# A change to a kernel

A Trainium2 kernel in raw Bass. Each change is traced through the code before it is run; then its result is given, and at the end why.

## The inputs

From the reference program:

~~~python
kernel_name = 'mk_adaln_attn_ffn_d1_seqx_r8_6bf23b'
~~~

The reference program's inputs, by name, type and shape:

~~~text
x: float32 [2, 512, 128]
cond_8: float32 [2, 8]
L0_cond_W_up: float32 [8, 256, 128]
L0_cond_b_up: float32 [8, 256]
L0_cond_W_gate: float32 [8, 256, 128]
L0_cond_b_gate: float32 [8, 256]
L0_cond_W_down: float32 [8, 128, 256]
L0_cond_b_down: float32 [8, 128]
L0_attn_Wq: float32 [128, 128]
L0_attn_bq: float32 [128]
L0_attn_Wk: float32 [128, 128]
L0_attn_bk: float32 [128]
L0_attn_Wv: float32 [128, 128]
L0_attn_bv: float32 [128]
L0_attn_Wo: float32 [128, 128]
L0_attn_bo: float32 [128]
L0_attn_conv_w: float32 [16, 16, 3]
L0_attn_conv_b: float32 [16]
L0_cond2_W_base: float32 [128, 128]
L0_cond2_b_base: float32 [128]
L0_cond2_As: float32 [8, 16, 128]
L0_cond2_Bs: float32 [8, 128, 16]
L0_ffn_wg: float32 [128, 8]
L0_ffn_w1: float32 [8, 128, 512]
L0_ffn_b1: float32 [8, 512]
L0_ffn_w2: float32 [8, 512, 128]
L0_ffn_b2: float32 [8, 128]
~~~

## The kernel

This version passes the check below. Parts that the changes do not touch are left out, as marked.

~~~python
import numpy as np
import concourse.bass as bass
from concourse import mybir
from contextlib import ExitStack
B, S, C = 2, 512, 128
H, DH, TAPS = 16, 8, 3
E, HE, HID = 8, 256, 512
T = B * S
NT = T // 128
QT = S // 128
G = 4
NG = H // G
U = G * QT
RING = 8
AHEAD = 4
CAP = T // E
VW = 32
NJ = HID // 128
BQ, BK, BO, BB, CW = 0, 1, 2, 3, 4
CB = CW + H * TAPS
B1 = CB + H
WG = B1 + E * NJ
LW = WG + E
BV = LW + B
NCOLS = BV + C
WU, WGT, WD, EB = 0, HE, 2 * HE, 2 * HE + 2 * C
EW = EB + 5
ID, TRI, IO8, IP, IOTA = 0, 128, 256, 264, 272
NCONST = IOTA + E * CAP
def build(nc, cond, wexp, xT, wqkvo, lora, cols, b2row, w1, w2, consts, out):
    f32, f32r = mybir.dt.float32, mybir.dt.float32r
    u32 = mybir.dt.uint32
    ALU, ACT, AX = mybir.AluOpType, mybir.ActivationFunctionType, mybir.AxisListType
    with ExitStack() as ctx:
        def sb(name, shape, dt=f32):
            return ctx.enter_context(nc.sbuf_tensor(name, shape, dt))
        def sem(name):
            return ctx.enter_context(nc.semaphore(name))
        banks = [ctx.enter_context(nc.psum_tensor(n, [128, 512], f32))
                 for n in ("sc0", "sc1", "sc2", "sc3", "tp0", "tp1", "pvbank", "misc")]
        SC, TP, PV, MISC = banks[0:4], banks[4:6], banks[6], banks[7]
# ... lines 42 to 46 left out
        xTs = sb("xTs", [128, T])
        wq = sb("wq", [128, 4, 128])
        lo_w = sb("lo_w", [128, 3, 128])
        bs = sb("bs", [128, B, 128])
        weff = sb("weff", [128, B, 128])
        col = sb("col", [128, NCOLS])
# ... lines 53 to 55 left out
        cst = sb("cst", [128, NCONST])
        ones = sb("ones", [128, 128])
        ident, tri = cst[:, ID:ID + 128], cst[:, TRI:TRI + 128]
        RAW = sb("RAW", [128, NG, S])
# ... lines 60 to 63 left out
        V = sb("V", [128, B, QT, H, DH])
        Vst = sb("Vst", [128, QT, G, VW])
# ... lines 66 to 74 left out
        Pb = sb("Pb", [128, RING, S])
        PT = sb("PT", [128, G, QT, S])
        rec = sb("rec", [128, QT, H])
        O = sb("O", [128, QT, C])
        OT = sb("OT", [128, S])
        x1T = sb("x1T", [128, S])
        X1 = sb("X1", [128, NT, C])
        zT = sb("zT", [128, S])
        Zh = sb("Zh", [128, NT, C], f32r)
        Zl = sb("Zl", [128, NT, C], f32r)
        lg = sb("lg", [128, QT, E])
        es = sb("es", [128, QT, E])
        eq = sb("eq", [128, QT, E])
        mask = sb("mask", [128, NT, E])
        r1 = sb("r1", [128, 8, QT])
        slot = sb("slot", [128, NT])
        gval = sb("gval", [128, NT])
        diag = OT[:, :].rearrange("p (q t) -> p q t", q=QT)
        SR = sb("SR", [128, T])
        D = sb("D", [128, NT, T], f32r)
# ... lines 95 to 100 left out
        DT = flat[:, 0:1024]
        HT = [flat[:, 1024 + 512 * i:1536 + 512 * i].rearrange("p (j s) -> p j s", j=NJ) for i in range(2)]
        CT = flat[:, 2048:3072]
        OUT = flat[:, 3072:4096].rearrange("p (t m) -> p t m", t=NT)
# ... lines 105 to 137 left out
            def fetch_taps(hd, o, n):
                src = col[:, CW + TAPS * o:CW + TAPS * (o + 1)] if isinstance(o, int) else \
                    col[:, bass.ds(CW + TAPS * o, TAPS)]
                pool.wait_ge(s["d"], hd)
                pool.tensor_copy(cwS[:, n, :], src).then_inc(s["cw"], 1)
            def low_half(hd, n):
                pool.wait_ge(s["cw"], hd + 3)
                pool.wait_ge(s["hi"], hd + 1)
                pool.tensor_tensor(Kl[:, n, :], kc[:, :], Kh[:, n, :].bitcast(f32), ALU.subtract)\
                    .then_inc(s["lo"], 1)
            def outer_taps(hd, b, n):
                pool.tensor_scalar(ta[:, :], Kp[:, b, 0:S], cwS[:, n, 0:1], 1.0, ALU.mult, ALU.mult)\
                    .then_inc(s["ac"], 1)
                pool.tensor_scalar(tc_[:, :], Kp[:, b, 2:S + 2], cwS[:, n, 2:3], 1.0, ALU.mult, ALU.mult)\
                    .then_inc(s["ac"], 1)
                pool.wait_ge(s["ac"], 2 * hd + 2)
                if not isinstance(hd, int) or hd >= 2:
                    pool.wait_ge(s["kc"], hd - 1)
                pool.tensor_tensor(td[:, n, :], ta[:, :], tc_[:, :], ALU.add).then_inc(s["d"], 1)
# ... lines 157 to 167 left out
            def group(b, g):
                for j in range(G):
                    hd = H * b + G * g + j
                    o = G * g + j + 4
                    over = isinstance(g, int) and o >= H
                    if isinstance(g, int) and hd + 4 >= B * H:
                        if hd + 2 < B * H:
                            pool.wait_ge(s["hi"], hd + 3)
                            pool.tensor_tensor(Kl[:, j % 2, :], kc[:, :], Kh[:, j % 2, :].bitcast(f32),
                                               ALU.subtract).then_inc(s["lo"], 1)
                        continue
                    fetch_taps(hd + 4, o - H if over else o, j % 2)
                    low_half(hd + 2, j % 2)
                    outer_taps(hd + 4, b + 1 if over else b, j % 2)
# ... lines 182 to 186 left out
        def _(act):
# ... lines 188 to 191 left out
            def high_first(hd):
                act.wait_ge(s["kc"], hd + 1)
                act.activation(Kh[:, hd, :], kc[:, :], ACT.Copy).then_inc(s["hi"], 1)
# ... lines 195 to 212 left out
            high_first(1)
            def high_half(hd, n):
                act.wait_ge(s["kc"], hd + 1)
                act.wait_ge(s["sc"], QT * (hd - 1))
                act.activation(Kh[:, n, :], kc[:, :], ACT.Copy).then_inc(s["hi"], 1)
            def exp(n, k):
                act.wait_ge(s["mx"], n + 2)
                act.activation(Pb[:, k, :], Pb[:, k, :], ACT.Exp, bias=nbias[:, k:k + 1], scale=-1.0)\
                    .then_inc(s["ex"], 1)
            def stage_values(b, g):
                gi = NG * b + g
                act.wait_ge(s["pv"], gi + 1)
                src = V[:, b, :, bass.ds(G * g, G), :] if not isinstance(g, int) else \
                    V[:, b, :, G * g:G * g + G, :]
                act.activation(Vst[:, :, :, 0:DH], src, ACT.Copy).then_inc(s["vst"], 1)
            def group(b, g):
                n0 = U * (NG * b + g)
                for u in range(U):
                    hd = H * b + G * g + u // QT
                    if u % QT == 0 and (not isinstance(g, int) or hd + 2 < B * H):
                        high_half(hd + 2, (u // QT) % 2)
                    if not isinstance(g, int) or n0 + u + AHEAD < U * NG * B:
                        exp(n0 + u + AHEAD, (u + AHEAD) % RING)
                    if u % 2 == 1:
                        act.wait_ge(s["tp"], n0 + u + 2)
                        act.wait_ge(s["pv"], NG * b + g + 1)
                        act.activation(PT[:, u // QT, :, (u % QT) * 128:(u % QT + 1) * 128],
                                       TP[1][:, :].rearrange("p (k q) -> p k q", k=QT), ACT.Copy)\
                            .then_inc(s["eva"], 1)
                    if u == 2:
                        stage_values(b, g)
# ... lines 244 to 247 left out
            def after(b):
                act.wait_ge(s["o2t"], b + 1)
                act.activation(OT[:, :], MISC[:, :], ACT.Copy).then_inc(s["ote"], 1)
                act.wait_ge(s["xtr"], b + 1)
                act.activation(X1[:, QT * b:QT * (b + 1), :], MISC[:, :].rearrange("p (t m) -> p t m", t=QT),
                               ACT.Copy).then_inc(s["xte"], 1)
                act.wait_ge(s["ztr"], b + 1)
                act.activation(Zh[:, QT * b:QT * (b + 1), :], MISC[:, :].rearrange("p (t m) -> p t m", t=QT),
                               ACT.Copy).then_inc(s["zhi"], 1)
                act.wait_ge(s["nl"], b + 1)
                act.activation(es[:, :, :], lg[:, :, :], ACT.Exp).then_inc(s["nla"], 1)
                act.wait_ge(s["srm"], b + 1)
                act.activation(SR[:, S * b:S * (b + 1)], MISC[:, :], ACT.Copy).then_inc(s["sre"], 1)
            for b in range(B):
                with act.Fori(0, NG - 1) as g:
                    group(b, g)
                group(b, NG - 1)
                after(b)
            act.wait_ge(s["dsp"], 1)
            act.activation(DT[:, 0:512], SC[0][:, :], ACT.Copy).then_inc(s["dtea"], 1)
            for e in range(E):
                if e % 2 == 0:
# ... lines 270 to 272 left out
                    for j in range(NJ):
                        act.activation(HT[0][:, j, :], SC[2][:, j * 128:(j + 1) * 128], ACT.Relu,
                                       bias=col[:, B1 + NJ * e + j:B1 + NJ * e + j + 1]).then_inc(s["heva"], 1)
                act.wait_ge(s["eom"], e + 1)
                act.activation(EOh[:, e, :], TP[e % 2][:, 0:C], ACT.Copy).then_inc(s["eoh"], 1)
# ... lines 278 to 280 left out
        def _(dve):
# ... lines 282 to 303 left out
            def middle_tap(hd, b, o, n):
                at = CW + TAPS * o + 1
                w = col[:, at:at + 1] if isinstance(o, int) else col[:, bass.ds(at, 1)]
                dve.wait_ge(s["d"], hd + 1)
                dve.wait_ge(s["lo"], hd)
                dve.scalar_tensor_tensor(kc[:, :], Kp[:, b, 1:S + 1], w, td[:, n, :], ALU.mult, ALU.add)\
                    .then_inc(s["kc"], 1)
            for b in range(B):
# ... lines 312 to 338 left out
                dve.tensor_tensor(Ql[:, b, :], q32[:, :], Qh[:, b, :].bitcast(f32), ALU.subtract)\
                    .then_inc(s["qlo"], 1)
            def maximum(n, k, o):
                cb = col[:, CB + o:CB + o + 1] if isinstance(o, int) else col[:, bass.ds(CB + o, 1)]
                dve.wait_ge(s["sc"], n + 1)
                dve.tensor_scalar(Pb[:, k, :], SC[k % 4][:, :], cb, None, ALU.subtract, ALU.min,
                                  accum_out=nbias[:, k:k + 1]).then_inc(s["mx"], 1)
            def group(b, g):
                n0 = U * (NG * b + g)
                for u in range(U):
                    m = u + AHEAD
                    go = not isinstance(g, int) or n0 + m < U * NG * B
                    over = isinstance(g, int) and G * g + m // QT >= H
                    if go:
                        maximum(n0 + m, m % RING, G * g + m // QT - (H if over else 0))
                    if u % 2 == 0:
                        dve.wait_ge(s["tp"], n0 + u + 2)
                        dve.wait_ge(s["pv"], NG * b + g + 1)
                        dve.tensor_copy(PT[:, u // QT, :, (u % QT) * 128:(u % QT + 1) * 128],
                                        TP[0][:, :].rearrange("p (k q) -> p k q", k=QT))\
                            .then_inc(s["evd"], 1)
                    hd = H * b + G * g + u // QT
                    if u % QT == 2 and (not isinstance(g, int) or hd + 3 < B * H):
                        nxt = isinstance(g, int) and G * g + u // QT + 3 >= H
                        middle_tap(hd + 3, b + 1 if nxt else b, G * g + u // QT + 3 - (H if nxt else 0),
                                   (u // QT + 1) % 2)
                dve.wait_ge(s["pv"], NG * b + g + 2)
                dst = RAW[:, bass.ds(g, 1), :] if not isinstance(g, int) else RAW[:, g:g + 1, :]
                dve.tensor_copy(dst, PV[:, :].rearrange("p (a q) -> p a q", a=1)).then_inc(s["raw"], 1)
            middle_tap(1, 0, 1, 1)
# ... lines 369 to 371 left out
            def after(b):
                tiles = slice(QT * b, QT * (b + 1))
                for q in range(QT):
                    dve.wait_ge(s["otr"], QT * b + q + 1)
                    t = MISC[:, :].rearrange("p (h w) -> p h w", w=VW)
                    if b:
                        dve.wait_ge(s["o2t"], b)
                    dve.reciprocal(rec[:, q, :], t[:, :, DH]).then_inc(s["rcp"], 1)
                    dve.wait_ge(s["rcp"], QT * b + q + 1)
                    r = rec[:, q, :].rearrange("p (h a) -> p h a", a=1)
                    dve.tensor_tensor(O[:, q, :].rearrange("p (h d) -> p h d", d=DH), t[:, :, 0:DH],
                                      r.broadcast_to([128, H, DH]), ALU.mult).then_inc(s["on"], 1)
                dve.wait_ge(s["wo"], b + 1)
                dve.scalar_tensor_tensor(x1T[:, :], MISC[:, :], col[:, BO:BO + 1], xTs[:, S * b:S * (b + 1)],
                                         ALU.add, ALU.add).then_inc(s["x1"], 1)
                dve.wait_ge(s["zmm"], b + 1)
                dve.tensor_scalar(zT[:, :], MISC[:, :], col[:, BB:BB + 1], None, ALU.add).then_inc(s["zte"], 1)
                dve.wait_ge(s["zhi"], b + 1)
                dve.tensor_tensor(Zl[:, tiles, :], MISC[:, :].rearrange("p (t m) -> p t m", t=QT),
                                  Zh[:, tiles, :].bitcast(f32), ALU.subtract).then_inc(s["zlo"], 1)
                n = [0]
                def step(ins):
                    n[0] += 1
                    ins.then_inc(s["nr"], 1)
                    dve.wait_ge(s["nr"], 14 * b + n[0])
                def over_experts(a):
                    return a.rearrange("p (t a) -> p t a", a=1).broadcast_to([128, QT, E])
                io8 = cst[:, IO8:IO8 + E].rearrange("p (a e) -> p a e", a=1).broadcast_to([128, QT, E])
                lmax, ssum, rs, gmax, idx, pos, keep, s1 = (r1[:, i, :] for i in range(8))
                L = MISC[:, 0:QT * E].rearrange("p (t e) -> p t e", e=E)
                dve.wait_ge(s["lgm"], b + 1)
                step(dve.tensor_reduce(lmax, L, AX.X, ALU.max))
                dve.tensor_tensor(lg[:, :, :], L, over_experts(lmax), ALU.subtract).then_inc(s["nl"], 1)
                dve.wait_ge(s["nla"], b + 1)
                step(dve.tensor_reduce(ssum, es[:, :, :], AX.X, ALU.add))
                step(dve.reciprocal(rs, ssum))
                step(dve.tensor_tensor(es[:, :, :], es[:, :, :], over_experts(rs), ALU.mult))
                step(dve.tensor_reduce(gmax, es[:, :, :], AX.X, ALU.max))
                step(dve.tensor_tensor(eq[:, :, :], es[:, :, :], over_experts(gmax), ALU.is_equal))
                step(dve.scalar_tensor_tensor(eq[:, :, :], eq[:, :, :], -float(E), io8, ALU.mult, ALU.add))
                step(dve.tensor_reduce(idx, eq[:, :, :], AX.X, ALU.min))
                step(dve.tensor_scalar(s1, idx, float(E), None, ALU.add))
                dve.tensor_tensor(mask[:, tiles, :], io8, over_experts(s1), ALU.is_equal).then_inc(s["msk"], 1)
                dve.wait_ge(s["cum"], b + 1)
                cum = MISC[:, 64:64 + QT * E].rearrange("p (t e) -> p t e", e=E)
                step(dve.tensor_tensor(eq[:, :, :], cum, mask[:, tiles, :], ALU.mult))
                step(dve.tensor_reduce(pos, eq[:, :, :], AX.X, ALU.add))
                step(dve.tensor_scalar(keep, pos, float(CAP), None, ALU.is_le))
                dve.tensor_tensor(gval[:, tiles], gmax, keep, ALU.mult).then_inc(s["rt"], 1)
                step(dve.scalar_tensor_tensor(s1, idx, float(CAP), pos, ALU.mult, ALU.add))
                step(dve.tensor_tensor(s1, s1, keep, ALU.mult))
                dve.tensor_scalar(slot[:, tiles], s1, -1.0, None, ALU.add).then_inc(s["slt"], 1)
                dve.wait_ge(s["slt"], b + 1)
                if b:
                    dve.wait_ge(s["srm"], b)
                for q in range(QT):
                    dve.tensor_scalar(diag[:, q, :], ident, slot[:, QT * b + q:QT * b + q + 1], None, ALU.mult)\
                        .then_inc(s["dg"], 1)
                for q in range(QT):
                    t = QT * b + q
                    dve.tensor_scalar(D[:, t, :], cst[:, IOTA:IOTA + T], slot[:, t:t + 1], None, ALU.is_equal)\
                        .then_inc(s["disp0"], 1)
            for b in range(B):
                with dve.Fori(0, NG - 1) as g:
                    group(b, g)
                group(b, NG - 1)
                if b == 0:
                    dve.wait_ge(s["cst"], 16)
                after(b)
            dve.wait_ge(s["dsp"], 2)
            dve.tensor_copy(DT[:, 512:1024], SC[1][:, :]).then_inc(s["dted"], 1)
            dve.wait_ge(s["sre"], B)
            def spread(e):
                dve.tensor_scalar(D[:, e, :], SR[:, :], cst[:, IP + e:IP + e + 1], None, ALU.is_equal)\
                    .then_inc(s["dt2"], 1)
# ... lines 447 to 467 left out
        def _(pe):
# ... lines 469 to 509 left out
            def scores(n, hd, b, u):
                k, q = u % 4, u % QT
                qh, ql = Qh[:, b, q * 128:(q + 1) * 128], Ql[:, b, q * 128:(q + 1) * 128]
                h2 = (u // QT) % 2
                if q == 0:
                    pe.wait_ge(s["hi"], hd + 1)
                    pe.wait_ge(s["lo"], hd + 1)
                pe.wait_ge(s["mx"], n - 2)
                pe.matmul(SC[k][:, :], ql, Kh[:, h2, :], start=True, stop=False)
                pe.matmul(SC[k][:, :], qh, Kl[:, h2, :], start=False, stop=False)
                pe.matmul(SC[k][:, :], qh, Kh[:, h2, :], start=False, stop=True).then_inc(s["sc"], 1)
            def group(b, g):
                gi = NG * b + g
                n0 = U * gi
                for u in range(U):
                    m = u + AHEAD
                    if not isinstance(g, int) or n0 + m < U * NG * B:
                        over = isinstance(g, int) and g == NG - 1 and m >= U
                        scores(n0 + m, H * b + G * g + m // QT, b + 1 if over else b, m)
                    pe.wait_ge(s["ex"], n0 + u + 2)
                    if u % 2 == 0:
                        pe.wait_ge(s["evd"], (U // 2) * gi + u // 2 + 1)
                    else:
                        pe.wait_ge(s["eva"], (U // 2) * gi + u // 2 + 1)
                    for k in range(QT):
                        mm = pe.transpose(TP[u % 2][:, k * 128:(k + 1) * 128],
                                          Pb[:, u % RING, k * 128:(k + 1) * 128], ident)
                    mm.then_inc(s["tp"], 1)
                pe.wait_ge(s["evd"], (U // 2) * gi + U // 2 + 1)
                pe.wait_ge(s["eva"], (U // 2) * gi + U // 2 + 1)
                pe.wait_ge(s["vst"], gi + 1)
                pe.wait_ge(s["raw"], gi + 1)
                for k in range(QT):
                    for j in range(G):
                        mm = pe.matmul(PV[32 * j:32 * j + VW, :], Vst[:, k, j, :], PT[:, j, k, :],
                                       start=(k == 0), stop=(k == QT - 1))
                mm.then_inc(s["pv"], 1)
            def after(b):
                pe.wait_ge(s["raw"], NG * (b + 1) + 1)
                for q in range(QT):
                    if q or b:
                        pe.wait_ge(s["on"] if q else s["sre"], QT * b + q if q else b)
                    for g in range(NG):
                        mm = pe.transpose(MISC[:, g * 128:(g + 1) * 128], RAW[:, g, q * 128:(q + 1) * 128], ident)
                    mm.then_inc(s["otr"], 1)
                pe.wait_ge(s["on"], QT * (b + 1))
                for q in range(QT):
                    mm = pe.transpose(MISC[:, q * 128:(q + 1) * 128], O[:, q, :], ident)
                mm.then_inc(s["o2t"], 1)
                pe.wait_ge(s["ote"], b + 1)
                pe.matmul(MISC[:, :], wq[:, 3, :], OT[:, :], start=True, stop=True).then_inc(s["wo"], 1)
                pe.wait_ge(s["x1"], b + 1)
                for q in range(QT):
                    mm = pe.transpose(MISC[:, q * 128:(q + 1) * 128], x1T[:, q * 128:(q + 1) * 128], ident)
                mm.then_inc(s["xtr"], 1)
                pe.wait_ge(s["xte"], b + 1)
                pe.matmul(MISC[:, :], weff[:, b, :], x1T[:, :], start=True, stop=True).then_inc(s["zmm"], 1)
                pe.wait_ge(s["zte"], b + 1)
                for q in range(QT):
                    mm = pe.transpose(MISC[:, q * 128:(q + 1) * 128], zT[:, q * 128:(q + 1) * 128], ident)
                mm.then_inc(s["ztr"], 1)
                pe.wait_ge(s["zlo"], b + 1)
                for q in range(QT):
                    mm = pe.matmul(MISC[:, q * E:(q + 1) * E], zT[:, q * 128:(q + 1) * 128], col[:, WG:WG + E],
                                   start=True, stop=True)
                mm.then_inc(s["lgm"], 1)
                pe.wait_ge(s["msk"], b + 1)
                for q in range(QT):
                    t = QT * b + q
                    for p in range(t + 1):
                        mm = pe.matmul(MISC[:, 64 + q * E:64 + (q + 1) * E], ones[:, :] if p < t else tri,
                                       mask[:, p, :], start=(p == 0), stop=(p == t))
                mm.then_inc(s["cum"], 1)
                pe.wait_ge(s["dg"], QT * (b + 1))
                pe.matmul(MISC[:, :], ones[:, :], diag[:, :, :], start=True, stop=True).then_inc(s["srm"], 1)
            pe.wait_ge(s["cst"], 16)
            pe.wait_ge(s["ones"], 1)
            pe.wait_ge(s["hm"], 2 * B)
            pe.transpose(TP[0][:, 0:128], ones[:, :], ident).then_inc(s["tp"], 1)
            pe.transpose(TP[0][:, 128:256], ones[:, :], ident).then_inc(s["pv"], 1)
            for k in range(AHEAD):
                if k == 0:
# ... lines 592 to 598 left out
                pe.matmul(SC[k][:, :], qh, Kl[:, 0, :], start=False, stop=False)
                pe.matmul(SC[k][:, :], qh, Kh[:, 0, :], start=False, stop=True).then_inc(s["sc"], 1)
            for b in range(B):
                with pe.Fori(0, NG - 1) as g:
                    group(b, g)
                group(b, NG - 1)
                after(b)
            for h in range(2):
                for t in range(NT):
                    if h == 0:
                        pe.wait_ge(s["disp0"], t + 1)
                    pe.matmul(SC[h][:, :], Zl[:, t, :], D[:, t, 512 * h:512 * (h + 1)],
                              start=(t == 0), stop=False)
                    mm = pe.matmul(SC[h][:, :], Zh[:, t, :], D[:, t, 512 * h:512 * (h + 1)],
                                   start=False, stop=(t == NT - 1))
                mm.then_inc(s["dsp"], 1)
            def up(e):
                pe.wait_ge(s["dtea"], 1)
                pe.wait_ge(s["dted"], 1)
                if e >= 2:
                    pe.wait_ge(s[("heva", "hevd")[e % 2]], NJ * (e // 2))
                for j in range(NJ):
                    mm = pe.matmul(SC[2 + e % 2][:, j * 128:(j + 1) * 128], w1s[:, e, j * 128:(j + 1) * 128],
                                   DT[:, e * CAP:(e + 1) * CAP], start=True, stop=True)
                mm.then_inc(s["hmm"], 1)
# ... lines 624 to 659 left out
def kernel(**a):
# ... lines 661 to 698 left out
    args = [nc.dram_tensor(k, v.shape, mybir.dt.from_np(v.dtype), kind="ExternalInput").ap()
            for k, v in arrays.items()]
    out = nc.dram_tensor("out", (T, C), mybir.dt.float32, kind="ExternalOutput").ap()
# ... lines 702 to 705 left out
~~~

## The check

Each version is built for the chip and then run in the instruction-level simulator with its race detector on. The run must end, and the outputs must be finite and agree with the reference within bounds. A version can fail by a data race, a semaphore race, a deadlock, NaN or inf, wrong values, a read of memory that it has not written, or a refusal by the build. The simulator fills memory that was never written with NaN and refuses most reads of bytes that still belong to an earlier tile.

## Change 1, to the kernel above

~~~diff
--- before.py
+++ after.py
@@ -13,6 +13,8 @@
 U = G * QT
 RING = 8
 AHEAD = 4
+TURN = 3
+STAGES = 14
 CAP = T // E
 VW = 32
 NJ = HID // 128
@@ -74,7 +76,7 @@
         nbias = sb("nbias", [128, RING])
         Pb = sb("Pb", [128, RING, S])
         PT = sb("PT", [128, G, QT, S])
-        rec = sb("rec", [128, QT, H])
+        rec = sb("rec", [128, NG, QT, G])
         O = sb("O", [128, QT, C])
         OT = sb("OT", [128, S])
         x1T = sb("x1T", [128, S])
@@ -220,49 +222,64 @@
                 act.activation(Pb[:, k, :], Pb[:, k, :], ACT.Exp, bias=nbias[:, k:k + 1], scale=-1.0)\
                     .then_inc(s["ex"], 1)
             def stage_values(b, g):
-                gi = NG * b + g
-                act.wait_ge(s["pv"], gi + 1)
+                act.wait_ge(s["pv"], H * b + G * g + 1)
                 src = V[:, b, :, bass.ds(G * g, G), :] if not isinstance(g, int) else \
                     V[:, b, :, G * g:G * g + G, :]
                 act.activation(Vst[:, :, :, 0:DH], src, ACT.Copy).then_inc(s["vst"], 1)
-            def group(b, g):
-                n0 = U * (NG * b + g)
-                for u in range(U):
-                    hd = H * b + G * g + u // QT
-                    if u % QT == 0 and (not isinstance(g, int) or hd + 2 < B * H):
-                        high_half(hd + 2, (u // QT) % 2)
-                    if not isinstance(g, int) or n0 + u + AHEAD < U * NG * B:
-                        exp(n0 + u + AHEAD, (u + AHEAD) % RING)
-                    if u % 2 == 1:
-                        act.wait_ge(s["tp"], n0 + u + 2)
-                        act.wait_ge(s["pv"], NG * b + g + 1)
-                        act.activation(PT[:, u // QT, :, (u % QT) * 128:(u % QT + 1) * 128],
-                                       TP[1][:, :].rearrange("p (k q) -> p k q", k=QT), ACT.Copy)\
-                            .then_inc(s["eva"], 1)
-                    if u == 2:
-                        stage_values(b, g)
+            def after(b, k):
+                tiles = slice(QT * b, QT * (b + 1))
+                by_token = MISC[:, :].rearrange("p (t m) -> p t m", t=QT)
+                if k == 4:
+                    act.wait_ge(s["o2t"], b + 1)
+                    act.activation(OT[:, :], MISC[:, :], ACT.Copy).then_inc(s["ote"], 1)
+                elif k == 6:
+                    act.wait_ge(s["xtr"], b + 1)
+                    act.activation(X1[:, tiles, :], by_token, ACT.Copy).then_inc(s["xte"], 1)
+                elif k == 8:
+                    act.wait_ge(s["ztr"], b + 1)
+                    act.activation(Zh[:, tiles, :], by_token, ACT.Copy).then_inc(s["zhi"], 1)
+                elif k == 9:
+                    act.wait_ge(s["nl"], b + 1)
+                    act.activation(es[:, :, :], lg[:, :, :], ACT.Exp).then_inc(s["nla"], 1)
+                elif k == 11:
+                    act.wait_ge(s["srm"], b + 1)
+                    act.activation(SR[:, S * b:S * (b + 1)], MISC[:, :], ACT.Copy).then_inc(s["sre"], 1)
+            def unit(b, g, u):
+                n = U * (NG * b + g) + u
+                hd = H * b + G * g + u // QT
+                if u % QT == 0 and (not isinstance(g, int) or hd + 2 < B * H):
+                    high_half(hd + 2, (u // QT) % 2)
+                if not isinstance(g, int) or n + AHEAD < U * NG * B:
+                    exp(n + AHEAD, (u + AHEAD) % RING)
+                if b == 1 and isinstance(g, int) and g == 0 and u >= 4:
+                    after(0, u - 4)
+                if u % 2 == 1:
+                    act.wait_ge(s["tp"], n + 2)
+                    act.activation(PT[:, u // QT % G, :, (u % QT) * 128:(u % QT + 1) * 128],
+                                   TP[1][:, :].rearrange("p (k q) -> p k q", k=QT), ACT.Copy)\
+                        .then_inc(s["eva"], 1)
+                if u == 3:
+                    stage_values(b, g)
             act.wait_ge(s["vev"], B)
             act.wait_ge(s["vpad"], 2)
             for k in range(AHEAD):
                 exp(k, k)
-            def after(b):
-                act.wait_ge(s["o2t"], b + 1)
-                act.activation(OT[:, :], MISC[:, :], ACT.Copy).then_inc(s["ote"], 1)
-                act.wait_ge(s["xtr"], b + 1)
-                act.activation(X1[:, QT * b:QT * (b + 1), :], MISC[:, :].rearrange("p (t m) -> p t m", t=QT),
-                               ACT.Copy).then_inc(s["xte"], 1)
-                act.wait_ge(s["ztr"], b + 1)
-                act.activation(Zh[:, QT * b:QT * (b + 1), :], MISC[:, :].rearrange("p (t m) -> p t m", t=QT),
-                               ACT.Copy).then_inc(s["zhi"], 1)
-                act.wait_ge(s["nl"], b + 1)
-                act.activation(es[:, :, :], lg[:, :, :], ACT.Exp).then_inc(s["nla"], 1)
-                act.wait_ge(s["srm"], b + 1)
-                act.activation(SR[:, S * b:S * (b + 1)], MISC[:, :], ACT.Copy).then_inc(s["sre"], 1)
-            for b in range(B):
-                with act.Fori(0, NG - 1) as g:
-                    group(b, g)
-                group(b, NG - 1)
-                after(b)
+            for u in range(TURN):
+                unit(0, 0, u)
+            with act.Fori(0, NG - 1) as g:
+                for u in range(TURN, U + TURN):
+                    unit(0, g, u)
+            for u in range(TURN, U):
+                unit(0, NG - 1, u)
+            for u in range(U + TURN):
+                unit(1, 0, u)
+            with act.Fori(1, NG - 1) as g:
+                for u in range(TURN, U + TURN):
+                    unit(1, g, u)
+            for u in range(TURN, U):
+                unit(1, NG - 1, u)
+            for k in range(STAGES):
+                after(1, k)
             act.wait_ge(s["dsp"], 1)
             act.activation(DT[:, 0:512], SC[0][:, :], ACT.Copy).then_inc(s["dtea"], 1)
             for e in range(E):
@@ -343,101 +360,119 @@
                 dve.wait_ge(s["sc"], n + 1)
                 dve.tensor_scalar(Pb[:, k, :], SC[k % 4][:, :], cb, None, ALU.subtract, ALU.min,
                                   accum_out=nbias[:, k:k + 1]).then_inc(s["mx"], 1)
-            def group(b, g):
-                n0 = U * (NG * b + g)
-                for u in range(U):
-                    m = u + AHEAD
-                    go = not isinstance(g, int) or n0 + m < U * NG * B
+            def raw_out(b, g):
+                dve.wait_ge(s["pv"], H * b + G * g + G + 1)
+                dst = RAW[:, g:g + 1, :] if isinstance(g, int) else RAW[:, bass.ds(g, 1), :]
+                dve.tensor_copy(dst, PV[:, :].rearrange("p (a q) -> p a q", a=1)).then_inc(s["raw"], 1)
+            def over_experts(a):
+                return a.rearrange("p (t a) -> p t a", a=1).broadcast_to([128, QT, E])
+            io8 = cst[:, IO8:IO8 + E].rearrange("p (a e) -> p a e", a=1).broadcast_to([128, QT, E])
+            lmax, ssum, rs, gmax, idx, pos, keep, s1 = (r1[:, i, :] for i in range(8))
+            def after(b, k):
+                tiles = slice(QT * b, QT * (b + 1))
+                n = [14 * b + (9 if k == 10 else 0)]
+                def step(ins):
+                    n[0] += 1
+                    ins.then_inc(s["nr"], 1)
+                    dve.wait_ge(s["nr"], n[0])
+                if k < 4:
+                    dve.wait_ge(s["otr"], NG * b + k + 1)
+                    t = MISC[:, :].rearrange("p (j t w) -> p t j w", j=G, t=QT)
+                    dve.reciprocal(rec[:, k, :, :], t[:, :, :, DH]).then_inc(s["rcp"], 1)
+                    dve.wait_ge(s["rcp"], NG * b + k + 1)
+                    r = rec[:, k, :, :].rearrange("p t (j a) -> p t j a", a=1)
+                    dve.tensor_tensor(O[:, :, k * G * DH:(k + 1) * G * DH].rearrange("p t (j d) -> p t j d", d=DH),
+                                      t[:, :, :, 0:DH], r.broadcast_to([128, QT, G, DH]), ALU.mult)\
+                        .then_inc(s["on"], 1)
+                elif k == 5:
+                    dve.wait_ge(s["wo"], b + 1)
+                    dve.scalar_tensor_tensor(x1T[:, :], MISC[:, :], col[:, BO:BO + 1], xTs[:, S * b:S * (b + 1)],
+                                             ALU.add, ALU.add).then_inc(s["x1"], 1)
+                elif k == 7:
+                    dve.wait_ge(s["zmm"], b + 1)
+                    dve.tensor_scalar(zT[:, :], MISC[:, :], col[:, BB:BB + 1], None, ALU.add).then_inc(s["zte"], 1)
+                elif k == 8:
+                    dve.wait_ge(s["zhi"], b + 1)
+                    dve.tensor_tensor(Zl[:, tiles, :], MISC[:, :].rearrange("p (t m) -> p t m", t=QT),
+                                      Zh[:, tiles, :].bitcast(f32), ALU.subtract).then_inc(s["zlo"], 1)
+                elif k == 9:
+                    L = MISC[:, 0:QT * E].rearrange("p (t e) -> p t e", e=E)
+                    dve.wait_ge(s["lgm"], b + 1)
+                    step(dve.tensor_reduce(lmax, L, AX.X, ALU.max))
+                    dve.tensor_tensor(lg[:, :, :], L, over_experts(lmax), ALU.subtract).then_inc(s["nl"], 1)
+                    dve.wait_ge(s["nla"], b + 1)
+                    step(dve.tensor_reduce(ssum, es[:, :, :], AX.X, ALU.add))
+                    step(dve.reciprocal(rs, ssum))
+                    step(dve.tensor_tensor(es[:, :, :], es[:, :, :], over_experts(rs), ALU.mult))
+                    step(dve.tensor_reduce(gmax, es[:, :, :], AX.X, ALU.max))
+                    step(dve.tensor_tensor(eq[:, :, :], es[:, :, :], over_experts(gmax), ALU.is_equal))
+                    step(dve.scalar_tensor_tensor(eq[:, :, :], eq[:, :, :], -float(E), io8, ALU.mult, ALU.add))
+                    step(dve.tensor_reduce(idx, eq[:, :, :], AX.X, ALU.min))
+                    step(dve.tensor_scalar(s1, idx, float(E), None, ALU.add))
+                    dve.tensor_tensor(mask[:, tiles, :], io8, over_experts(s1), ALU.is_equal).then_inc(s["msk"], 1)
+                elif k == 10:
+                    dve.wait_ge(s["cum"], b + 1)
+                    cum = MISC[:, 64:64 + QT * E].rearrange("p (t e) -> p t e", e=E)
+                    step(dve.tensor_tensor(eq[:, :, :], cum, mask[:, tiles, :], ALU.mult))
+                    step(dve.tensor_reduce(pos, eq[:, :, :], AX.X, ALU.add))
+                    step(dve.tensor_scalar(keep, pos, float(CAP), None, ALU.is_le))
+                    dve.tensor_tensor(gval[:, tiles], gmax, keep, ALU.mult).then_inc(s["rt"], 1)
+                    step(dve.scalar_tensor_tensor(s1, idx, float(CAP), pos, ALU.mult, ALU.add))
+                    step(dve.tensor_tensor(s1, s1, keep, ALU.mult))
+                    dve.tensor_scalar(slot[:, tiles], s1, -1.0, None, ALU.add).then_inc(s["slt"], 1)
+                    dve.wait_ge(s["slt"], b + 1)
+                    for q in range(QT):
+                        dve.tensor_scalar(diag[:, q, :], ident, slot[:, QT * b + q:QT * b + q + 1], None, ALU.mult)\
+                            .then_inc(s["dg"], 1)
+                elif k >= 11:
+                    for t in {11: (0, 1), 12: (2,), 13: (3,)}.get(k, ()):
+                        t += QT * b
+                        dve.tensor_scalar(D[:, t, :], cst[:, IOTA:IOTA + T], slot[:, t:t + 1], None, ALU.is_equal)\
+                            .then_inc(s["disp0"], 1)
+            def unit(b, g, u):
+                n = U * (NG * b + g) + u
+                m, j = u + AHEAD, u // QT
+                if not isinstance(g, int) or n + AHEAD < U * NG * B:
                     over = isinstance(g, int) and G * g + m // QT >= H
-                    if go:
-                        maximum(n0 + m, m % RING, G * g + m // QT - (H if over else 0))
-                    if u % 2 == 0:
-                        dve.wait_ge(s["tp"], n0 + u + 2)
-                        dve.wait_ge(s["pv"], NG * b + g + 1)
-                        dve.tensor_copy(PT[:, u // QT, :, (u % QT) * 128:(u % QT + 1) * 128],
-                                        TP[0][:, :].rearrange("p (k q) -> p k q", k=QT))\
-                            .then_inc(s["evd"], 1)
-                    hd = H * b + G * g + u // QT
-                    if u % QT == 2 and (not isinstance(g, int) or hd + 3 < B * H):
-                        nxt = isinstance(g, int) and G * g + u // QT + 3 >= H
-                        middle_tap(hd + 3, b + 1 if nxt else b, G * g + u // QT + 3 - (H if nxt else 0),
-                                   (u // QT + 1) % 2)
-                dve.wait_ge(s["pv"], NG * b + g + 2)
-                dst = RAW[:, bass.ds(g, 1), :] if not isinstance(g, int) else RAW[:, g:g + 1, :]
-                dve.tensor_copy(dst, PV[:, :].rearrange("p (a q) -> p a q", a=1)).then_inc(s["raw"], 1)
-            middle_tap(1, 0, 1, 1)
+                    maximum(n + AHEAD, m % RING, G * g + m // QT - (H if over else 0))
+                if b == 1 and isinstance(g, int) and g == 0 and u >= 4:
+                    after(0, u - 4)
+                if u % 2 == 0:
+                    dve.wait_ge(s["tp"], n + 2)
+                    dve.tensor_copy(PT[:, j % G, :, (u % QT) * 128:(u % QT + 1) * 128],
+                                    TP[0][:, :].rearrange("p (k q) -> p k q", k=QT))\
+                        .then_inc(s["evd"], 1)
+                if u % QT == 2 and (not isinstance(g, int) or H * b + G * g + j + 3 < B * H):
+                    over = isinstance(g, int) and G * g + j + 3 >= H
+                    middle_tap(H * b + G * g + j + 3, b + 1 if over else b,
+                               G * g + j + 3 - (H if over else 0), (j + 1) % 2)
+                if u == U + 2:
+                    if isinstance(g, int) and b:
+                        dve.wait_ge(s["otr"], NG * b)
+                    raw_out(b, g)
+                elif u == 2 and b == 1:
+                    raw_out(0, NG - 1)
             for k in range(AHEAD):
                 maximum(k, k, 0)
             middle_tap(2, 0, 2, 0)
-            def after(b):
-                tiles = slice(QT * b, QT * (b + 1))
-                for q in range(QT):
-                    dve.wait_ge(s["otr"], QT * b + q + 1)
-                    t = MISC[:, :].rearrange("p (h w) -> p h w", w=VW)
-                    if b:
-                        dve.wait_ge(s["o2t"], b)
-                    dve.reciprocal(rec[:, q, :], t[:, :, DH]).then_inc(s["rcp"], 1)
-                    dve.wait_ge(s["rcp"], QT * b + q + 1)
-                    r = rec[:, q, :].rearrange("p (h a) -> p h a", a=1)
-                    dve.tensor_tensor(O[:, q, :].rearrange("p (h d) -> p h d", d=DH), t[:, :, 0:DH],
-                                      r.broadcast_to([128, H, DH]), ALU.mult).then_inc(s["on"], 1)
-                dve.wait_ge(s["wo"], b + 1)
-                dve.scalar_tensor_tensor(x1T[:, :], MISC[:, :], col[:, BO:BO + 1], xTs[:, S * b:S * (b + 1)],
-                                         ALU.add, ALU.add).then_inc(s["x1"], 1)
-                dve.wait_ge(s["zmm"], b + 1)
-                dve.tensor_scalar(zT[:, :], MISC[:, :], col[:, BB:BB + 1], None, ALU.add).then_inc(s["zte"], 1)
-                dve.wait_ge(s["zhi"], b + 1)
-                dve.tensor_tensor(Zl[:, tiles, :], MISC[:, :].rearrange("p (t m) -> p t m", t=QT),
-                                  Zh[:, tiles, :].bitcast(f32), ALU.subtract).then_inc(s["zlo"], 1)
-                n = [0]
-                def step(ins):
-                    n[0] += 1
-                    ins.then_inc(s["nr"], 1)
-                    dve.wait_ge(s["nr"], 14 * b + n[0])
-                def over_experts(a):
-                    return a.rearrange("p (t a) -> p t a", a=1).broadcast_to([128, QT, E])
-                io8 = cst[:, IO8:IO8 + E].rearrange("p (a e) -> p a e", a=1).broadcast_to([128, QT, E])
-                lmax, ssum, rs, gmax, idx, pos, keep, s1 = (r1[:, i, :] for i in range(8))
-                L = MISC[:, 0:QT * E].rearrange("p (t e) -> p t e", e=E)
-                dve.wait_ge(s["lgm"], b + 1)
-                step(dve.tensor_reduce(lmax, L, AX.X, ALU.max))
-                dve.tensor_tensor(lg[:, :, :], L, over_experts(lmax), ALU.subtract).then_inc(s["nl"], 1)
-                dve.wait_ge(s["nla"], b + 1)
-                step(dve.tensor_reduce(ssum, es[:, :, :], AX.X, ALU.add))
-                step(dve.reciprocal(rs, ssum))
-                step(dve.tensor_tensor(es[:, :, :], es[:, :, :], over_experts(rs), ALU.mult))
-                step(dve.tensor_reduce(gmax, es[:, :, :], AX.X, ALU.max))
-                step(dve.tensor_tensor(eq[:, :, :], es[:, :, :], over_experts(gmax), ALU.is_equal))
-                step(dve.scalar_tensor_tensor(eq[:, :, :], eq[:, :, :], -float(E), io8, ALU.mult, ALU.add))
-                step(dve.tensor_reduce(idx, eq[:, :, :], AX.X, ALU.min))
-                step(dve.tensor_scalar(s1, idx, float(E), None, ALU.add))
-                dve.tensor_tensor(mask[:, tiles, :], io8, over_experts(s1), ALU.is_equal).then_inc(s["msk"], 1)
-                dve.wait_ge(s["cum"], b + 1)
-                cum = MISC[:, 64:64 + QT * E].rearrange("p (t e) -> p t e", e=E)
-                step(dve.tensor_tensor(eq[:, :, :], cum, mask[:, tiles, :], ALU.mult))
-                step(dve.tensor_reduce(pos, eq[:, :, :], AX.X, ALU.add))
-                step(dve.tensor_scalar(keep, pos, float(CAP), None, ALU.is_le))
-                dve.tensor_tensor(gval[:, tiles], gmax, keep, ALU.mult).then_inc(s["rt"], 1)
-                step(dve.scalar_tensor_tensor(s1, idx, float(CAP), pos, ALU.mult, ALU.add))
-                step(dve.tensor_tensor(s1, s1, keep, ALU.mult))
-                dve.tensor_scalar(slot[:, tiles], s1, -1.0, None, ALU.add).then_inc(s["slt"], 1)
-                dve.wait_ge(s["slt"], b + 1)
-                if b:
-                    dve.wait_ge(s["srm"], b)
-                for q in range(QT):
-                    dve.tensor_scalar(diag[:, q, :], ident, slot[:, QT * b + q:QT * b + q + 1], None, ALU.mult)\
-                        .then_inc(s["dg"], 1)
-                for q in range(QT):
-                    t = QT * b + q
-                    dve.tensor_scalar(D[:, t, :], cst[:, IOTA:IOTA + T], slot[:, t:t + 1], None, ALU.is_equal)\
-                        .then_inc(s["disp0"], 1)
-            for b in range(B):
-                with dve.Fori(0, NG - 1) as g:
-                    group(b, g)
-                group(b, NG - 1)
-                if b == 0:
-                    dve.wait_ge(s["cst"], 16)
-                after(b)
+            for u in range(TURN):
+                unit(0, 0, u)
+            with dve.Fori(0, NG - 1) as g:
+                for u in range(TURN, U + TURN):
+                    unit(0, g, u)
+            for u in range(TURN, U):
+                unit(0, NG - 1, u)
+            dve.wait_ge(s["cst"], 16)
+            for u in range(U + TURN):
+                unit(1, 0, u)
+            with dve.Fori(1, NG - 1) as g:
+                for u in range(TURN, U + TURN):
+                    unit(1, g, u)
+            for u in range(TURN, U):
+                unit(1, NG - 1, u)
+            raw_out(1, NG - 1)
+            for k in range(STAGES):
+                after(1, k)
             dve.wait_ge(s["dsp"], 2)
             dve.tensor_copy(DT[:, 512:1024], SC[1][:, :]).then_inc(s["dted"], 1)
             dve.wait_ge(s["sre"], B)
@@ -518,70 +553,77 @@
                 pe.matmul(SC[k][:, :], ql, Kh[:, h2, :], start=True, stop=False)
                 pe.matmul(SC[k][:, :], qh, Kl[:, h2, :], start=False, stop=False)
                 pe.matmul(SC[k][:, :], qh, Kh[:, h2, :], start=False, stop=True).then_inc(s["sc"], 1)
-            def group(b, g):
+            def outputs(hd, j, gi):
+                pe.wait_ge(s["evd"], 2 * hd + 3)
+                pe.wait_ge(s["eva"], 2 * hd + 3)
+                if j == 0:
+                    pe.wait_ge(s["vst"], gi + 1)
+                    pe.wait_ge(s["raw"], gi + 1)
+                for k in range(QT):
+                    for t in range(QT):
+                        mm = pe.matmul(PV[32 * t:32 * t + VW, 128 * j:128 * (j + 1)], Vst[:, k, j, :],
+                                       PT[:, j, k, 128 * t:128 * (t + 1)], start=(k == 0), stop=(k == QT - 1))
+                mm.then_inc(s["pv"], 1)
+            def after(b, k):
+                def turn(src, name):
+                    for q in range(QT):
+                        mm = pe.transpose(MISC[:, q * 128:(q + 1) * 128], src(q), ident)
+                    mm.then_inc(s[name], 1)
+                if k < 4:
+                    if k:
+                        pe.wait_ge(s["on"], NG * b + k)
+                    elif b:
+                        pe.wait_ge(s["sre"], b)
+                    pe.wait_ge(s["raw"], NG * (b + 1) + 1)
+                    turn(lambda j: RAW[:, k, j * 128:(j + 1) * 128], "otr")
+                elif k == 4:
+                    pe.wait_ge(s["on"], NG * (b + 1))
+                    turn(lambda q: O[:, q, :], "o2t")
+                elif k == 5:
+                    pe.wait_ge(s["ote"], b + 1)
+                    pe.matmul(MISC[:, :], wq[:, 3, :], OT[:, :], start=True, stop=True).then_inc(s["wo"], 1)
+                elif k == 6:
+                    pe.wait_ge(s["x1"], b + 1)
+                    turn(lambda q: x1T[:, q * 128:(q + 1) * 128], "xtr")
+                elif k == 7:
+                    pe.wait_ge(s["xte"], b + 1)
+                    pe.matmul(MISC[:, :], weff[:, b, :], x1T[:, :], start=True, stop=True).then_inc(s["zmm"], 1)
+                elif k == 8:
+                    pe.wait_ge(s["zte"], b + 1)
+                    turn(lambda q: zT[:, q * 128:(q + 1) * 128], "ztr")
+                elif k == 9:
+                    pe.wait_ge(s["zlo"], b + 1)
+                    for q in range(QT):
+                        mm = pe.matmul(MISC[:, q * E:(q + 1) * E], zT[:, q * 128:(q + 1) * 128],
+                                       col[:, WG:WG + E], start=True, stop=True)
+                    mm.then_inc(s["lgm"], 1)
+                elif k == 10:
+                    pe.wait_ge(s["msk"], b + 1)
+                    for q in range(QT):
+                        t = QT * b + q
+                        for p in range(t + 1):
+                            mm = pe.matmul(MISC[:, 64 + q * E:64 + (q + 1) * E], ones[:, :] if p < t else tri,
+                                           mask[:, p, :], start=(p == 0), stop=(p == t))
+                    mm.then_inc(s["cum"], 1)
+                elif k == 11:
+                    pe.wait_ge(s["dg"], QT * (b + 1))
+                    pe.matmul(MISC[:, :], ones[:, :], diag, start=True, stop=True).then_inc(s["srm"], 1)
+            def unit(b, g, u):
                 gi = NG * b + g
-                n0 = U * gi
-                for u in range(U):
-                    m = u + AHEAD
-                    if not isinstance(g, int) or n0 + m < U * NG * B:
-                        over = isinstance(g, int) and g == NG - 1 and m >= U
-                        scores(n0 + m, H * b + G * g + m // QT, b + 1 if over else b, m)
-                    pe.wait_ge(s["ex"], n0 + u + 2)
-                    if u % 2 == 0:
-                        pe.wait_ge(s["evd"], (U // 2) * gi + u // 2 + 1)
-                    else:
-                        pe.wait_ge(s["eva"], (U // 2) * gi + u // 2 + 1)
-                    for k in range(QT):
-                        mm = pe.transpose(TP[u % 2][:, k * 128:(k + 1) * 128],
-                                          Pb[:, u % RING, k * 128:(k + 1) * 128], ident)
-                    mm.then_inc(s["tp"], 1)
-                pe.wait_ge(s["evd"], (U // 2) * gi + U // 2 + 1)
-                pe.wait_ge(s["eva"], (U // 2) * gi + U // 2 + 1)
-                pe.wait_ge(s["vst"], gi + 1)
-                pe.wait_ge(s["raw"], gi + 1)
+                n, m = U * gi + u, u + AHEAD
+                if not isinstance(g, int) or n + AHEAD < U * NG * B:
+                    over = isinstance(g, int) and G * g + m // QT >= H
+                    scores(n + AHEAD, H * b + G * g + m // QT, b + 1 if over else b, m)
+                pe.wait_ge(s["ex"], n + 2)
+                pe.wait_ge(s["evd" if u % 2 == 0 else "eva"], (U // 2) * gi + u // 2 + 1)
                 for k in range(QT):
-                    for j in range(G):
-                        mm = pe.matmul(PV[32 * j:32 * j + VW, :], Vst[:, k, j, :], PT[:, j, k, :],
-                                       start=(k == 0), stop=(k == QT - 1))
-                mm.then_inc(s["pv"], 1)
-            def after(b):
-                pe.wait_ge(s["raw"], NG * (b + 1) + 1)
-                for q in range(QT):
-                    if q or b:
-                        pe.wait_ge(s["on"] if q else s["sre"], QT * b + q if q else b)
-                    for g in range(NG):
-                        mm = pe.transpose(MISC[:, g * 128:(g + 1) * 128], RAW[:, g, q * 128:(q + 1) * 128], ident)
-                    mm.then_inc(s["otr"], 1)
-                pe.wait_ge(s["on"], QT * (b + 1))
-                for q in range(QT):
-                    mm = pe.transpose(MISC[:, q * 128:(q + 1) * 128], O[:, q, :], ident)
-                mm.then_inc(s["o2t"], 1)
-                pe.wait_ge(s["ote"], b + 1)
-                pe.matmul(MISC[:, :], wq[:, 3, :], OT[:, :], start=True, stop=True).then_inc(s["wo"], 1)
-                pe.wait_ge(s["x1"], b + 1)
-                for q in range(QT):
-                    mm = pe.transpose(MISC[:, q * 128:(q + 1) * 128], x1T[:, q * 128:(q + 1) * 128], ident)
-                mm.then_inc(s["xtr"], 1)
-                pe.wait_ge(s["xte"], b + 1)
-                pe.matmul(MISC[:, :], weff[:, b, :], x1T[:, :], start=True, stop=True).then_inc(s["zmm"], 1)
-                pe.wait_ge(s["zte"], b + 1)
-                for q in range(QT):
-                    mm = pe.transpose(MISC[:, q * 128:(q + 1) * 128], zT[:, q * 128:(q + 1) * 128], ident)
-                mm.then_inc(s["ztr"], 1)
-                pe.wait_ge(s["zlo"], b + 1)
-                for q in range(QT):
-                    mm = pe.matmul(MISC[:, q * E:(q + 1) * E], zT[:, q * 128:(q + 1) * 128], col[:, WG:WG + E],
-                                   start=True, stop=True)
-                mm.then_inc(s["lgm"], 1)
-                pe.wait_ge(s["msk"], b + 1)
-                for q in range(QT):
-                    t = QT * b + q
-                    for p in range(t + 1):
-                        mm = pe.matmul(MISC[:, 64 + q * E:64 + (q + 1) * E], ones[:, :] if p < t else tri,
-                                       mask[:, p, :], start=(p == 0), stop=(p == t))
-                mm.then_inc(s["cum"], 1)
-                pe.wait_ge(s["dg"], QT * (b + 1))
-                pe.matmul(MISC[:, :], ones[:, :], diag[:, :, :], start=True, stop=True).then_inc(s["srm"], 1)
+                    mm = pe.transpose(TP[u % 2][:, k * 128:(k + 1) * 128],
+                                      Pb[:, u % RING, k * 128:(k + 1) * 128], ident)
+                mm.then_inc(s["tp"], 1)
+                if u % QT == 1 and not (isinstance(g, int) and b + g == 0 and u == 1):
+                    outputs(H * b + G * g + u // QT - 1, (u // QT - 1) % G, gi - (1 if u == 1 else 0))
+                if b == 1 and isinstance(g, int) and g == 0 and u >= 3:
+                    after(0, u - 3)
             pe.wait_ge(s["cst"], 16)
             pe.wait_ge(s["ones"], 1)
             pe.wait_ge(s["hm"], 2 * B)
@@ -598,11 +640,23 @@
                 pe.matmul(SC[k][:, :], ql, Kh[:, 0, :], start=True, stop=False)
                 pe.matmul(SC[k][:, :], qh, Kl[:, 0, :], start=False, stop=False)
                 pe.matmul(SC[k][:, :], qh, Kh[:, 0, :], start=False, stop=True).then_inc(s["sc"], 1)
-            for b in range(B):
-                with pe.Fori(0, NG - 1) as g:
-                    group(b, g)
-                group(b, NG - 1)
-                after(b)
+            for u in range(TURN):
+                unit(0, 0, u)
+            with pe.Fori(0, NG - 1) as g:
+                for u in range(TURN, U + TURN):
+                    unit(0, g, u)
+            for u in range(TURN, U):
+                unit(0, NG - 1, u)
+            for u in range(U + TURN):
+                unit(1, 0, u)
+            with pe.Fori(1, NG - 1) as g:
+                for u in range(TURN, U + TURN):
+                    unit(1, g, u)
+            for u in range(TURN, U):
+                unit(1, NG - 1, u)
+            outputs(B * H - 1, G - 1, B * NG - 1)
+            for k in range(STAGES):
+                after(1, k)
             for h in range(2):
                 for t in range(NT):
                     if h == 0:
~~~

### Trace

1. Hunks, in order.
 - Constants: `TURN = 3`, `STAGES = 14`.
 - `rec` becomes `[128, NG, QT, G]`, the same bytes as before.
 - ACT: `stage_values` waits on `pv` per head. `after` is split into stages and `unit` replaces `group`. PT slot is `u // QT % G`, and the `pv` wait before the PT copy goes.
 - DVE: `raw_out`, staged `after` and `unit`. The hunk removes `group`, the old `after`, the `o2t` and `srm` waits, and the line `middle_tap(1, 0, 1, 1)`. It keeps `maximum(k, k, 0)` and `middle_tap(2, 0, 2, 0)`.
 - PE: `outputs` runs per head into PV column blocks, `after` is staged, `unit` is new.
 - Each driver: three units, a `Fori`, the rest, then batch 1 with `after(0, ·)` interleaved.

2. PV matmuls. `PV[32 * t:32 * t + VW, 128 * j:128 * (j + 1)]`, with `start=(k == 0)`. Could a start in head j=1 ruin head j=0? The Trainium skill's PSUM page states that the starting matmul clears bits over bank × written quadrant, not data. Head 0 is already finished when head 1 starts, and the four open t groups lie in four different quadrants. The sums survive.

3. Layout. RAW holds `[32t+w, 128j+q]`. The transpose of block j gives MISC columns `(j t w)`, and DVE reads `"p (j t w) -> p t j w"`. O columns `k*32 + 8j + d` match head 4k+j. The operands have three free dims, and only one tensor input is in PSUM. Layout agrees.

4. PT reuse without the `pv` wait. Head 4 writes slot 0 from unit 16 and waits `tp >= 18`. Outputs of head 0 are issued at PE unit 5. The TensorE page says MATMULs complete in program order, so unit 16's transpose increment follows that read. No overlap.

5. Counts.
 - `outputs(hd)` waits `evd >= 2*hd+3`: hd=0 needs 3, which is one initial increment (the old waits imply it) plus units 0 and 2. hd=31 needs 65, which is 1+64.
 - `stage_values` for group 1 waits `pv >= 5`; head 3 is output at PE unit 17, and ACT reaches this at unit 19.
 - `raw_out(0, 3)` at DVE unit (1,0,2) waits `pv >= 17`; head 15 is output at PE unit (1,0,1).
 - The last `raw_out` waits 33, which is 1+32.
 These are met.

6. Interleaved stages. PE runs stage k at u=k+3; ACT and DVE run it at u=k+4, ahead of their TP copies.
 - At u=3, PE stage 0 waits `raw >= 5`, given by DVE at u=2.
 - At u=8, PE stage 5 waits `ote`; ACT stage 4 runs at its u=8 after `o2t` from PE u=7.
 - At u=13, PE stage 10 waits `msk`; DVE stage 9 waits `lgm` from PE u=12 and `nla` from ACT u=13.
 - `step` counts 9 in stage 9 and 5 in stage 10, so 14 per batch.
 - Stages 14 and 15 do nothing.
 The removed `o2t` and `srm` waits are covered by later PE increments (`otr`, `cum`), which follow them in PE order. No cycle arises here.

7. The removed line `middle_tap(1, 0, 1, 1)`. Does any added line recreate it? The added calls inside `unit` use `H * b + G * g + j + 3`, whose smallest value is 3 (unit (0,0,2)). The context keeps `middle_tap(2, 0, 2, 0)`. The three context lines from `for k in range(AHEAD)` to that call are old lines 369 to 371, which follow the removed line directly. The header offsets (+17 before the hunk, +35 after) leave no room for a hidden hunk elsewhere on DVE. So head 1's tap is issued nowhere in the changed version.

8. What that does to `kc`. Head 0's increment lies in left-out lines. The passing code's waits index `kc` so that head hd is ready at hd+1, so the base is zero and head 0 brings 1. Without head 1, the next increment comes from `middle_tap(2, 0, 2, 0)`.
 - That call runs `dve.wait_ge(s["lo"], hd)`, that is `lo >= 2`: the low halves of heads 0 and 1.
 - `low_half(1)` on Pool runs `pool.wait_ge(s["hi"], hd + 1)`, so `hi >= 2`.
 - The second `hi` comes from `high_first(1)` on ACT, which runs `act.wait_ge(s["kc"], hd + 1)`, so `kc >= 2`.
 - `kc` stands at 1, and its next increment sits behind the `lo >= 2` wait on DVE.
 The chain DVE → Pool → ACT → DVE closes on itself.

9. Could an unseen line break it? Pool's lines 157 to 167 hold the starting low halves, but any second low half must subtract `Kh` of head 1, which only `high_first(1)` fills. A lower need for `lo` would contradict the passing code's single `kc` buffer, protected exactly by `lo >= hd`. DVE does get as far as this call: `maximum(0..3)` waits for `sc` from head 0 scores, which of `hi` and `lo` need only `hi >= 1` and `lo >= 1`. DVE then stops at `middle_tap(2)`, ACT is stopped before its first `exp`, and PE waits for `ex`.

10. Weighing. Layout, PSUM flags, PT reuse and the staged tail all hold. The deleted head 1 tap starves `kc` on every schedule, early in the run, before an output or a stale value can be produced. The forecast is a deadlock among DVE, Pool and ACT.

Verdict before the run: it deadlocks (chance of passing: 4 in 100).

### Result

The version deadlocked.

~~~text
DeadlockException: Deadlock detected!
simulate(): machine quiescent with 15 timeline(s) still parked — deadlock:
  Core 0: DVE waits for PL, PL waits for ACT, ACT waits for DVE.
  The program has branches, so an instruction said to be still to come may never run.
  Core 0: DVE is stuck at I-1060 (TensorScalarPtr, kernel.py:326): s_lo (Sem141) is 1 and must be >= 2. PL I-143 (TensorTensor, kernel.py:148) would add 1, but PL is stuck at it; 14 
~~~

## Trying a fix

Steps 7 to 9 found this. The message's `s_lo` at 1, needing 2, is DVE inside `middle_tap(2, 0, 2, 0)`; the Pool instruction it names is the subtraction held by `hi`, and ACT's missing count is head 1's `kc`. The repair must supply that tap before head 2's.

~~~diff
--- before.py
+++ after.py
@@ -453,4 +453,5 @@
                 elif u == 2 and b == 1:
                     raw_out(0, NG - 1)
+            middle_tap(1, 0, 1, 1)
             for k in range(AHEAD):
                 maximum(k, k, 0)
~~~

Head 1's tap raises `kc` to 2, so ACT can fill `Kh` for head 1 and Pool can raise `lo` to 2 before head 2's tap. Every later `kc` count again matches its head. The risk is a second fault in the staged tail or the per-head `PV` outputs, which have not yet run. Their counts, recounted across the loop joins and batch 1, close without a cycle, so a pass is likely. Chance of passing: 90 in 100.

The patched version passed the check.

The run confirms that the restored call ends the deadlock, and the rest of the change ran through to agreeing outputs; the patched version was not run on a chip. The patch cures the fault and gives up no part of the new schedule. The call could also stand between the `maximum` loop and `middle_tap(2, 0, 2, 0)`, since those four calls need only head 0's scores; that place was not run.

## Why change 1 failed

The rule follows from the code and the message: a semaphore wait whose only increment lies behind it on the same ring of engines never ends. Before the change, the bare call that stood between DVE's `group` and the `maximum` loop supplied the `kc` increment that ACT needs, ahead of DVE's wait on `lo`. A chip would hang too (not run): the debugging page of the Trainium skill lists unsatisfiable semaphore waits as a cause of hangs.

The trace in hindsight. The forecast was right, by the true cause. Steps 7 and 8 decided it, and they hold. Step 9 is wrong on one side point: PE does not wait for `ex`. In `unit(0, 0, 0)` it first calls `scores` for head 1 with `q == 0`, and stops there at `pe.wait_ge(s["hi"], hd + 1)`, needing 2; the ring does not rest on this. Step 8's base count for `kc` and step 9's account of Pool's first low halves rested on left-out lines; the message and the pass of the patched version bear them out. That pass is also consistent with steps 2 to 6, the layout, PV flags, PT reuse and counts, in the simulator only.

To carry over. When a rewrite replaces a block of helper definitions and loops, check each removed bare call at its edges for a successor: list which head or index each remaining call covers, and see that every semaphore count still has its producer.
